# Routed-row padding stores and SP step order at the hand-over to the expert loop, both layers

A Trainium2 kernel in raw Bass, reviewed for correctness before it was run.

## The reference

~~~python
import numpy as np
import jax
import jax.numpy as jnp
def _softmax(x, axis=-1):
    return jax.nn.softmax(x, axis=axis)
def _gelu(x):
    return jax.nn.gelu(x, approximate=True)
def _silu(x):
    return jax.nn.silu(x)
def _sigmoid(x):
    return jax.nn.sigmoid(x)
def _layernorm(x, axis=-1, eps=1e-05):
    m = jnp.mean(x, axis=axis, keepdims=True)
    v = jnp.var(x, axis=axis, keepdims=True)
    return (x - m) / jnp.sqrt(v + eps)
def _scatter_add(tgt, idx, src, axis=0):
    return tgt.at[idx].add(src)
def _segment_sum(src, seg, n):
    return jax.ops.segment_sum(src, seg, n)
kernel_name = 'mk_hybrid_d1_jaxref_r8_5054dd'
def setup_inputs(seed: int=0):
    np.random.seed(seed)
    _w = jnp.asarray
    def _L0_attn_a_setup():
        import jax, jax.numpy as jnp
        import numpy as np
        NUM_HEADS = 16
        BLOCK_SIZE = 64
        key = jax.random.key(seed)
        ks = jax.random.split(key, 4)
        B, S, D = (4, 1024, 128)
        x = jax.random.normal(ks[0], (B, S, D), dtype=jnp.float32)
        Wq = jax.random.normal(ks[1], (D, D), dtype=jnp.float32) * 0.02
        Wk = jax.random.normal(ks[2], (D, D), dtype=jnp.float32) * 0.02
        Wv = jax.random.normal(ks[3], (D, D), dtype=jnp.float32) * 0.02
        bq = jnp.zeros((D,), dtype=jnp.float32)
        bk = jnp.zeros((D,), dtype=jnp.float32)
        bv = jnp.zeros((D,), dtype=jnp.float32)
        return {'x': x, 'Wq': Wq, 'bq': bq, 'Wk': Wk, 'bk': bk, 'Wv': Wv, 'bv': bv}
    _L0_attn_a_in = _L0_attn_a_setup()
    def _L0_attn_b_setup():
        import jax, jax.numpy as jnp
        import numpy as np
        H = 16
        def _toroidal_bias(S, dtype):
            eye = jnp.eye(S, dtype=dtype)
            return eye + jnp.roll(eye, 1, axis=1) + jnp.roll(eye, -1, axis=1)
        key = jax.random.key(seed)
        ks = jax.random.split(key, 7)
        E = 128
        S, B = (256, 2)
        sc = 0.02
        return {'x': jax.random.normal(ks[0], (S, B, E), dtype=jnp.float32), 'w_tor': jax.random.normal(ks[1], (E, E), dtype=jnp.float32) * sc, 'b_tor': jax.random.normal(ks[2], (E,), dtype=jnp.float32) * sc, 'in_proj_w': jax.random.normal(ks[3], (3 * E, E), dtype=jnp.float32) * sc, 'in_proj_b': jax.random.normal(ks[4], (3 * E,), dtype=jnp.float32) * sc, 'out_w': jax.random.normal(ks[5], (E, E), dtype=jnp.float32) * sc, 'out_b': jax.random.normal(ks[6], (E,), dtype=jnp.float32) * sc}
    _L0_attn_b_in = _L0_attn_b_setup()
    def _L0_ffn_setup():
        import jax, jax.numpy as jnp
        import numpy as np
        D_MODEL = 128
        HIDDEN = 512
        NUM_EXPERTS = 8
        TOP_K = 2
        DEPTH = 12
        DEPTH_SCALE = 1.0 / np.sqrt(DEPTH)
        key = jax.random.key(seed)
        k_x, k_r, k_g, k_u, k_d = jax.random.split(key, 5)
        s_in = 1.0 / np.sqrt(D_MODEL)
        s_hid = 1.0 / np.sqrt(HIDDEN)
        return {'x': jax.random.normal(k_x, (2, 256, D_MODEL), dtype=jnp.float32), 'Wr': jax.random.normal(k_r, (D_MODEL, NUM_EXPERTS), dtype=jnp.float32) * s_in, 'Wg': jax.random.normal(k_g, (NUM_EXPERTS, D_MODEL, HIDDEN), dtype=jnp.float32) * s_in, 'Wu': jax.random.normal(k_u, (NUM_EXPERTS, D_MODEL, HIDDEN), dtype=jnp.float32) * s_in, 'Wd': jax.random.normal(k_d, (NUM_EXPERTS, HIDDEN, D_MODEL), dtype=jnp.float32) * s_hid}
    _L0_ffn_in = _L0_ffn_setup()
    _d = {'L0_attn_a_x': _L0_attn_a_in['x'], 'L0_attn_a_Wq': _L0_attn_a_in['Wq'], 'L0_attn_a_bq': _L0_attn_a_in['bq'], 'L0_attn_a_Wk': _L0_attn_a_in['Wk'], 'L0_attn_a_bk': _L0_attn_a_in['bk'], 'L0_attn_a_Wv': _L0_attn_a_in['Wv'], 'L0_attn_a_bv': _L0_attn_a_in['bv'], 'L0_attn_b_w_tor': _L0_attn_b_in['w_tor'], 'L0_attn_b_b_tor': _L0_attn_b_in['b_tor'], 'L0_attn_b_in_proj_w': _L0_attn_b_in['in_proj_w'], 'L0_attn_b_in_proj_b': _L0_attn_b_in['in_proj_b'], 'L0_attn_b_out_w': _L0_attn_b_in['out_w'], 'L0_attn_b_out_b': _L0_attn_b_in['out_b'], 'L0_ffn_Wr': _L0_ffn_in['Wr'], 'L0_ffn_Wg': _L0_ffn_in['Wg'], 'L0_ffn_Wu': _L0_ffn_in['Wu'], 'L0_ffn_Wd': _L0_ffn_in['Wd']}
    _x0 = _d['L0_attn_a_x']
    _d['L0_attn_a_x'] = jax.random.normal(jax.random.fold_in(jax.random.key(seed), 1), (16, 256, 128), dtype=_x0.dtype)
    del _x0
    return _d
def reference(L0_attn_a_x, L0_attn_a_Wq, L0_attn_a_bq, L0_attn_a_Wk, L0_attn_a_bk, L0_attn_a_Wv, L0_attn_a_bv, L0_attn_b_w_tor, L0_attn_b_b_tor, L0_attn_b_in_proj_w, L0_attn_b_in_proj_b, L0_attn_b_out_w, L0_attn_b_out_b, L0_ffn_Wr, L0_ffn_Wg, L0_ffn_Wu, L0_ffn_Wd):
    def _L0_attn_a_ref(x, Wq, bq, Wk, bk, Wv, bv):
        import jax, jax.numpy as jnp
        import numpy as np
        NUM_HEADS = 16
        BLOCK_SIZE = 64
        B, S, D = x.shape
        H, bs = (NUM_HEADS, BLOCK_SIZE)
        d = D // H
        nb = S // bs
        q = (x @ Wq + bq).reshape(B, nb, bs, H, d)
        k = (x @ Wk + bk).reshape(B, nb, bs, H, d)
        v = (x @ Wv + bv).reshape(B, nb, bs, H, d)
        scale = 1.0 / jnp.sqrt(jnp.asarray(d, dtype=x.dtype))
        scores = jnp.einsum('bnihd,bnjhd->bnhij', q, k) * scale
        attn = jax.nn.softmax(scores, axis=-1)
        out = jnp.einsum('bnhij,bnjhd->bnihd', attn, v)
        return out.reshape(B, S, D)
    def _L0_attn_b_ref(x, w_tor, b_tor, in_proj_w, in_proj_b, out_w, out_b):
        import jax, jax.numpy as jnp
        import numpy as np
        H = 16
        def _toroidal_bias(S, dtype):
            eye = jnp.eye(S, dtype=dtype)
            return eye + jnp.roll(eye, 1, axis=1) + jnp.roll(eye, -1, axis=1)
        S, B, E = x.shape
        hd = E // H
        scale = 1.0 / jnp.sqrt(jnp.asarray(hd, dtype=x.dtype))
        xt = x @ w_tor.T + b_tor
        qkv = xt @ in_proj_w.T + in_proj_b
        q, k, v = jnp.split(qkv, 3, axis=-1)
        def to_heads(t):
            return t.reshape(S, B, H, hd).transpose(1, 2, 0, 3)
        q, k, v = (to_heads(q), to_heads(k), to_heads(v))
        bias = _toroidal_bias(S, x.dtype)
        scores = jnp.einsum('bhqd,bhkd->bhqk', q * scale, k) + bias
        attn = jax.nn.softmax(scores, axis=-1)
        o = jnp.einsum('bhqk,bhkd->bhqd', attn, v)
        o = o.transpose(2, 0, 1, 3).reshape(S, B, E)
        return o @ out_w.T + out_b
    def _L0_ffn_ref(x, Wr, Wg, Wu, Wd):
        import jax, jax.numpy as jnp
        import numpy as np
        D_MODEL = 128
        HIDDEN = 512
        NUM_EXPERTS = 8
        TOP_K = 2
        DEPTH = 12
        DEPTH_SCALE = 1.0 / np.sqrt(DEPTH)
        B, T, C = x.shape
        flat_x = x.reshape(-1, C)
        logits = flat_x @ Wr
        top_vals, top_idx = jax.lax.top_k(logits, TOP_K)
        rw = jax.nn.softmax(top_vals.astype(jnp.float32), axis=-1).astype(x.dtype)
        combine = jnp.sum(rw[..., None] * jax.nn.one_hot(top_idx, NUM_EXPERTS, dtype=x.dtype), axis=1)
        g = jnp.einsum('nc,ech->neh', flat_x, Wg)
        u = jnp.einsum('nc,ech->neh', flat_x, Wu)
        h = jax.nn.silu(g) * u
        eo = jnp.einsum('neh,ehc->nec', h, Wd) * DEPTH_SCALE
        out = jnp.einsum('ne,nec->nc', combine, eo)
        return out.reshape(B, T, C)
    x = L0_attn_a_x
    x = x + _L0_attn_a_ref(_layernorm(x, axis=-1), L0_attn_a_Wq, L0_attn_a_bq, L0_attn_a_Wk, L0_attn_a_bk, L0_attn_a_Wv, L0_attn_a_bv)
    x = x + _L0_ffn_ref(_layernorm(x, axis=-1), L0_ffn_Wr, L0_ffn_Wg, L0_ffn_Wu, L0_ffn_Wd)
    x = x + _L0_attn_b_ref(_layernorm(x, axis=-1), L0_attn_b_w_tor, L0_attn_b_b_tor, L0_attn_b_in_proj_w, L0_attn_b_in_proj_b, L0_attn_b_out_w, L0_attn_b_out_b)
    x = x + _L0_ffn_ref(_layernorm(x, axis=-1), L0_ffn_Wr, L0_ffn_Wg, L0_ffn_Wu, L0_ffn_Wd)
    return x
_drawn_inputs = setup_inputs
def setup_inputs(seed=0):
    import zlib
    import numpy as np
    out = dict(_drawn_inputs(seed))
    spreads = {'L0_attn_a_bq': (0.0, 0.8), 'L0_attn_a_bk': (0.0, 2.0), 'L0_attn_a_bv': (0.0, 0.1)}
    factors = {'L0_attn_a_Wq': 8.0,
     'L0_attn_a_Wk': 8.0,
     'L0_attn_b_w_tor': 8.0,
     'L0_attn_b_b_tor': 8.0,
     'L0_attn_b_in_proj_w': 8.0,
     'L0_attn_b_in_proj_b': 8.0,
     'L0_attn_b_out_w': 7.375,
     'L0_attn_b_out_b': 8.0}
    for name, (base, spread) in spreads.items():
        noise = np.random.default_rng([zlib.crc32(name.encode()), seed]).standard_normal(out[name].shape)
        drawn = base * np.exp(spread * noise) if base else spread * noise
        out[name] = jnp.asarray(drawn.astype(out[name].dtype))
    for name, factor in factors.items():
        out[name] = (out[name] * factor).astype(out[name].dtype)
    return out
~~~

## The kernel before

This version passed the check below.

Parts that the change does not touch are left out, as marked.

~~~python
from contextlib import ExitStack
import numpy as np
import concourse.bass as bass
from concourse import mybir
F32 = mybir.dt.float32
F32R = mybir.dt.float32r
BF16 = mybir.dt.bfloat16
I32 = mybir.dt.int32
U32 = mybir.dt.uint32
ALU = mybir.AluOpType
ACT = mybir.ActivationFunctionType
X = mybir.AxisListType.X
P = 128
ROWS, POSITIONS, D = 16, 256, 128
TOKENS = ROWS * POSITIONS
TILES = TOKENS // P
HEADS, HD = 16, 8
SCALE = 1.0 / float(np.sqrt(np.float32(HD)))
EPS = 1e-5
BATCH = 4
TB = BATCH * P
QUADS = TILES // BATCH
PAIRS = TILES // 2
EXPERTS, HIDDEN, TOPK = 8, 512, 2
CHUNKS = HIDDEN // P
DEPTH_SCALE = float(1.0 / np.sqrt(12))
WIDE = 2 * P
REGION = TOKENS + WIDE
STEPS = 39
BEHIND = 2
SPARE = STEPS - TOPK * TOKENS // WIDE
AHEAD = 8
COUNTED = 4
REGION_ROWS = EXPERTS * REGION + SPARE * WIDE
C_IDENT, C_UPPER, C_BIAS, C_EYE, C_EXPERT, C_BASE, C_STEP, C_ROOT, C_TOKEN, C_OUT, C_TAIL, C_HEAD, C_AFTER, C_END = (int(x) for x in np.cumsum(
    [0, P, P, 32, 32, EXPERTS, EXPERTS, STEPS, 1, TILES, TILES, 2, 4, STEPS]))
ROW = D + 6
def constants():
# ... lines 39 to 48 left out
    c[:, C_EXPERT:C_BASE] = np.arange(EXPERTS)
    c[:, C_BASE:C_STEP] = np.arange(EXPERTS) * REGION
    c[:, C_STEP:C_ROOT] = np.arange(STEPS)
    c[:, C_ROOT] = -0.5
# ... lines 53 to 67 left out
def settle(k, eng):
    eng.sem_inc(k.idle, 1)
def loop(eng, step, start, first, unroll, passes, end):
    for t in range(start, first):
        step(t, t)
    if passes:
        with eng.Fori(0, passes) as i:
            for v in range(unroll):
                step(i * unroll + (first + v), first + v)
    for t in range(first + unroll * passes, end):
        step(t, t)
class Kernel:
    pass
def allocate(nc, ctx):
    k = Kernel()
    k.nc = nc
    def sb(name, shape, dt=F32):
        return ctx.enter_context(nc.sbuf_tensor(name, shape, dt))
    k.idle = ctx.enter_context(nc.semaphore("idle"))
    k.used = []
    k.clearing = set()
    def sem(name, late=False):
        num = next(n for n in nc.free_semaphores if late or n not in k.clearing)
        k.used.append(nc.alloc_semaphore(name, num=num))
        return k.used[-1]
    k.sem = sem
    k.wide = [ctx.enter_context(nc.psum_tensor(f"wide{i}", [P, 1024], F32)) for i in range(4)]
    k.bank = [k.wide[i // 2][:, i % 2 * 512:(i % 2 + 1) * 512] for i in range(8)]
    k.stream = sb("stream", [P, TILES, ROW])
    k.const = sb("const", [P, C_END])
    k.ident = k.const[:, C_IDENT:C_UPPER]
    k.upper = sb("upper", [P, P], BF16)
    k.ones = sb("ones", [P, P], BF16)
    k.tails = sb("tails", [P, 2, ROW])
    k.step_expert = sb("step_expert", [P, STEPS])
    k.table = sb("table", [1, STEPS + BEHIND, 3], I32)
# ... lines 104 to 117 left out
def opening(k, d, sb, room):
# ... lines 119 to 125 left out
    TORUS, Q, K, V = 2, 3, 4, 5
# ... lines 127 to 137 left out
    LOADS, MAPS = 2, 4
# ... lines 139 to 154 left out
    def sp_spare(sp):
        sp.wait_ge(staged, 2)
        for j in range(SPARE):
            sp.dma_start(d.routed[EXPERTS * REGION + j * WIDE:EXPERTS * REGION + (j + 1) * WIDE, :].rearrange("(b p) c -> p b c", p=P),
                             k.tails[:, :, :]).then_inc(cleared, 16)
    def act_loads(act):
        for c in range(2):
# ... lines 162 to 177 left out
    def dve_stage(dve):
        for empty in (k.tails,):
            nc.vector.memset(empty[:, :, 0:D], 0.0)
            nc.vector.memset(empty[:, :, D + 1], -1.0)
            last = nc.vector.memset(empty[:, :, D + 2:ROW], 0.0)
        last.then_inc(staged, 1)
        nc.vector.memset(k.offset[:, :], 0.0)
# ... lines 185 to 191 left out
    def dve_copies(dve):
# ... lines 193 to 197 left out
        dve.wait_ge(staged, 1)
        nc.vector.tensor_copy(k.tails[:, :, D], k.const[:, C_TAIL:C_HEAD]).then_inc(staged, 1)
    def dve_fold(dve):
        dve.wait_ge(folded, 1)
# ... lines 202 to 236 left out
def crossed(ap, n, tiles):
    return ap.rearrange("(s b m t) c -> m b s (t c)", s=ROWS, b=8, t=tiles)[bass.ds(n, 1)].rearrange("m b s x -> (m b) s x")
def first_steps(k, dve, r, ps, part):
    nc = k.nc
# ... lines 241 to 251 left out
    elif part == 3:
        nc.vector.tensor_scalar(r.first_jump[:, :], r.first_f[:, :], -float(WIDE), float(REGION), ALU.mult, ALU.add)
        nc.vector.tensor_tensor_scan(r.first_upto[:, :], r.first_f[:, :], k.tails[:, 0, 0:EXPERTS], 0.0, ALU.add, ALU.add)\
            .then_inc(r.first_sem, 1)
    elif part == 4:
# ... lines 257 to 274 left out
    else:
        nc.vector.scalar_tensor_tensor(k.table[:, 0:AHEAD, 0], steps[0:1, :], float(WIDE), r.first_row[0:1, :], ALU.mult, ALU.add)\
            .then_inc(r.first_sem, 1)
def last_steps(k, dve, r, ps, part):
# ... lines 279 to 286 left out
    if part == 1:
        nc.vector.memset(r.capped, 0.0)
        nc.vector.tensor_scalar(r.base[:, :], r.taken_ahead[:, 0:1], float(WIDE), -float(WIDE * AHEAD), ALU.mult, ALU.add)
        nc.vector.tensor_scalar(r.tiles_i[:, :], r.count_i[:, :], WIDE - 1, None, ALU.add).then_inc(r.table_sem, 1)
    elif part == 2:
        nc.vector.tensor_scalar(r.tiles_i[:, :], r.tiles_i[:, :], 8, None, ALU.arith_shift_right).then_inc(r.table_sem, 1)
# ... lines 293 to 297 left out
    elif part == 5:
        nc.vector.tensor_scalar(r.jump[:, :], r.jump[:, :], -float(WIDE), float(REGION), ALU.mult, ALU.add)
        nc.vector.tensor_tensor_scan(r.upto[:, :], r.tiles_f[:, :], k.tails[:, 0, 0:EXPERTS], float(AHEAD), ALU.add, ALU.add)\
            .then_inc(r.table_sem, 1)
    elif part == 6:
# ... lines 303 to 316 left out
    elif part == 10:
        nc.vector.scalar_tensor_tensor(r.row_f[:, :], steps, float(WIDE), r.row_f[:, :], ALU.mult, ALU.add).then_inc(r.table_sem, 1)
    else:
        nc.vector.tensor_scalar(k.table[:, AHEAD:STEPS, 0], r.row_f[0:1, :], r.base[0:1, 0:1], None, ALU.add).then_inc(r.table_sem, 1)
LAST_PARTS = 12
FIRST_PARTS = 9
# ... lines 323 to 326 left out
def joined_experts(k, d, layer, sb, kz, xT, table_sem):
# ... lines 328 to 338 left out
    PASSES = (STEPS - AHEAD) // 4
    spare_x, spare_y = ((4, 5), (7, 6))[layer]
    psG, psU = (k.bank[0], k.bank[2]), (k.bank[1], k.bank[3])
    psY = k.bank[spare_y][:, 0:2 * D]
    psX = k.bank[spare_x][:, 0:WIDE]
    rows = [sb(f"moe_rows{u}", [P, 2, ROW]) for u in range(2)]
    place = [sb(f"moe_place{u}", [P, 2], U32) for u in range(2)]
    out = [sb(f"moe_out{u}", [P, 2, D]) for u in range(2)]
    hi = [sb(f"moe_hi{u}", [P, WIDE], F32R) for u in range(2)]
    lo = [sb(f"moe_lo{u}", [P, WIDE], F32R) for u in range(2)]
    other = [sb(f"moe_other{v}", [P, 2]) for v in range(4)]
    weight = [sb(f"moe_weight{v}", [P, 2]) for v in range(4)]
# ... lines 351 to 353 left out
    hid = [kz[:, 2 * u:2 * u + 2, :].rearrange("p a c -> p (a c)") for u in range(2)]
    def sp_step(n, s):
        sp = k.nc.sync
        row = sp.value_load(k.table[0:1, bass.ds(n, 1), 0:1].rearrange("p a c -> p (a c)"), min_val=0, max_val=REGION_ROWS - WIDE)
        if s >= 2:
            weighed.before(sp, n, 2)
            settle(k, sp)
        u = s % 2
        sp.dma_start(rows[u][:, :, :], d.routed[bass.ds(row, WIDE), :].rearrange("(b p) c -> p b c", p=P)).then_inc(loaded[u], 16)
    def sp_rest(sp):
        loop(sp, sp_step, AHEAD, AHEAD, 4, PASSES, STEPS)
    def pool_step(n, s):
        pool = nc.gpsimd
        u = s % 2
        out_ready.wait(pool, n)
        if s >= 3:
            upto = pool.value_load(k.table[0:1, bass.ds(n, 1), 2:3].rearrange("p a c -> p (a c)"), min_val=32, max_val=32 * STEPS)
            pool.wait_ge(landed[1 - u], upto)
        elif s:
            pool.wait_ge(landed[1 - u], 32)
        settle(k, pool)
        for b in range(2):
            pool.indirect_dma_start(total[:, :], bass.IndirectOffsetOnAxis(ap=place[u][:, b:b + 1], axis=0),
                                    out[u][:, b, :], None, bounds_check=TOKENS - 1, oob_is_err=False,
                                    compute_op=ALU.add).then_inc(landed[u], 16)
# ... lines 379 to 392 left out
    def expert_of(eng, n):
        both = eng.value_load(k.table[0:1, bass.ds(n, 1), 1:2].rearrange("p a c -> p (a c)"), min_val=0, max_val=EXPERTS * EXPERTS - 1)
        return both % EXPERTS
    def half_of(e, j, h):
        return k.wgu[:, bass.ds(e, 1), j, :, h * WIDE:(h + 1) * WIDE].rearrange("p a b c -> p (a b) c")
    def hold_gate(e, h):
        settle(k, nc.scalar)
        nc.scalar.activation(held[:, 0, :, h * WIDE:(h + 1) * WIDE], half_of(e, 0, h), ACT.Copy).then_inc(gate_there.sem, 1)
    def hold_up(e, h):
        settle(k, nc.vector)
        nc.vector.tensor_copy(held[:, 1, :, h * WIDE:(h + 1) * WIDE], half_of(e, 1, h)).then_inc(up_there.sem, 1)
    def first_gates():
        e = expert_of(nc.scalar, 0)
# ... lines 406 to 411 left out
    def experts_of(n):
        both = nc.tensor.value_load(k.table[0:1, bass.ds(n, 1), 1:2].rearrange("p a c -> p (a c)"),
                                    min_val=0, max_val=EXPERTS * EXPERTS - 1)
        return both // EXPERTS
    def up(n, s, h):
# ... lines 417 to 424 left out
        for j, (ps, done) in enumerate(((psG[h], gated), (psU[h], upped))):
            for i in range(2):
                at = (2 * h + i) * P
                for x, part, first, final in ((hi, 0, True, False), (lo, 0, False, False), (hi, 1, False, True)):
                    last = nc.tensor.matmul(ps[:, i * WIDE:(i + 1) * WIDE],
                                            held[:, j, part, at:at + P], x[u][:, :],
                                            start=first, stop=final)
            last.then_inc(done.sem, 1)
    def down(n, s, e):
# ... lines 434 to 437 left out
        for b in range(2):
            for c in range(CHUNKS):
                last = nc.tensor.matmul(psY[:, b * D:(b + 1) * D], hid[u][:, c * WIDE + b * P:c * WIDE + (b + 1) * P],
                                        k.wd[:, bass.ds(e, 1), c, :].rearrange("p a c -> p (a c)"),
                                        start=c == 0, stop=c == CHUNKS - 1)
        last.then_inc(downed.sem, 1)
# ... lines 444 to 504 left out
    def halve(n, s):
# ... lines 506 to 512 left out
        settle(k, dve)
        nc.vector.scalar_tensor_tensor(other[v][:, :], rows[u][:, :, D + 1], k.step_expert[:, bass.ds(n, 1)],
                                       rows[u][:, :, D + 3], ALU.not_equal, ALU.mult)
        nc.vector.tensor_copy(token[v][:, :], rows[u][:, :, D]).then_inc(placed.sem, 1)
        placed.wait(dve, n)
        nc.vector.tensor_tensor(weight[v][:, :], other[v][:, :], rows[u][:, :, D + 2], ALU.add).then_inc(weighed.sem, 1)
    def make_hidden(n, s, h, e=None):
        upped.wait(nc.vector, n, h + 1)
        glowing.wait(nc.vector, n, h + 1)
        nc.vector.tensor_tensor(hid[s % 2][:, h * 2 * WIDE:(h + 1) * 2 * WIDE], psU[h][:, :], glow[h][:, :], ALU.mult)\
            .then_inc(hidden.sem, 1)
        if e is not None:
# ... lines 525 to 551 left out
    def dve_rest(dve):
# ... lines 553 to 559 left out
        loop(dve, dve_step, AHEAD, AHEAD, 4, PASSES, STEPS + 1)
    m.sp_step, m.sp_rest, m.pool_step, m.pool_rest = sp_step, sp_rest, pool_step, pool_rest
    m.low, m.first_gates, m.first_ups, m.act_both, m.make_both, m.expert_of = low, first_gates, first_ups, act_both, make_both, expert_of
    m.pe_start, m.turn, m.up_half, m.down_alone, m.pe_step, m.pe_rest = pe_start, turn, up, down_alone, pe_step, pe_rest
# ... lines 564 to 567 left out
def first_layer(k, d):
    nc = k.nc
    tag = "la"
    BLK = 64
# ... lines 572 to 574 left out
    scored, peaked, shifted, flat, risen, mixed, mixed_copied, flipped, inverted, divided, based, summed = counted(
        k, tag, "scored", "peaked", "shifted", "flat", "risen", "mixed", "mixed_copied", "flipped",
        "inverted", "divided", "based", "summed")
    (stat2, moments2, rooted2, part_rooted2, turned2, copied2, logits, taken, topped, indexed, hot_there, picked,
     seen_there, ranked, spotted, placed) = counted(
        k, tag, "stat2", "moments2", "rooted2", "part_rooted2", "turned2", "copied2", "logits", "taken", "topped",
        "indexed", "hot", "picked", "seen", "ranked", "spotted", "placed")
    (staged0, staged1, staged2, staged3, weights_high, weights_low, wd_loaded, sent, kept, tails, totals, table_sem, gap, gap_scaled, risen2, cleared,
     o_cleared, weighed, sent_first, kept_first, totals_first, first_sem, warmed) = counted(
        k, tag, "staged0", "staged1", "staged2", "staged3", "weights_high", "weights_low", "wd_loaded", "sent", "kept", "tails", "totals", "table",
        "gap", "gap_scaled", "risen2", "cleared", "o_cleared", "weighed", "sent_first", "kept_first", "totals_first", "first", "warmed")
    staged = (staged0, staged1, staged2, staged3)
    psS = k.wide[0:2]
    psP, psO, psX = k.bank[4:6], k.bank[6], k.bank[7]
    EARLY = {-4: (0,), -2: (1,), -1: (2, 3), 1: (4, 5), 2: (6, 7)}
    with ExitStack() as ctx:
        sb = lambda name, shape, dt=F32: ctx.enter_context(nc.sbuf_tensor(f"{tag}_{name}", shape, dt))
        two = lambda name, shape, dt=F32: [sb(f"{name}{u}", shape, dt) for u in range(2)]
        each = lambda name, shape: [sb(f"{name}{c}", shape) for c in range(QUADS)]
        stats, mom, root_in, rstd, nmr = (each(x, s) for x, s in (
            ("stats", [P, BATCH, 6]), ("mom", [P, BATCH, 2]), ("root_in", [P, 2, BATCH]), ("rstd", [P, BATCH]), ("nmr", [P, BATCH])))
        stats2, mom2, root_in2 = (two(x, s) for x, s in (
            ("stats2", [P, BATCH, 6]), ("mom2", [P, BATCH, 2]), ("root_in2", [P, 2, BATCH])))
        norm = sb("norm", [P, BATCH, D])
        x2T = sb("x2T", [P, TB])
        xT, qT = two("xT", [P, TB]), sb("qT", [P, TB])
        kz = two("kz", [P, 4, TB])
        stand = two("stand", [P, BATCH, 2, 8, 2 * (HD + 1)])
        prob = two("prob", [P, 2, 2 * TB])
        probT = [[[sb(f"probT{u}{gp}{w}", [P, TB]) for w in range(2)] for gp in range(2)] for u in range(2)]
        most = two("most", [P, HEADS])
        side = sb("side", [P, TB])
        inv = sb("inv", [P, 2 * HEADS])
        mix = two("mix", [P, 2, D])
        logit = sb("logit", [P, BATCH, EXPERTS])
        top = two("top", [P, BATCH, 8])
        index = sb("index", [P, BATCH, 8], U32)
        hot = two("hot", [P, BATCH, TOPK, EXPERTS])
        both = two("both", [P, BATCH + 1, EXPERTS], BF16)
        spot = sb("spot", [P, BATCH, TOPK, EXPERTS])
        place = sb("place", [P, TILES, TOPK], U32)
        less, rise, total = (two(x, [P, BATCH]) for x in ("less", "rise", "total"))
        stage = [sb(f"stage{u}", [P, HIDDEN]) for u in range(4)]
        r = Kernel()
        r.totals, r.table_sem = totals, table_sem
        r.totals_first, r.first_sem = totals_first, first_sem
        r.row_f, r.capped = side[:, 0:STEPS - AHEAD], side[0:1, TB // 2:TB // 2 + STEPS + 2 * BEHIND]
        r.other = side[0:1, P:P + STEPS - AHEAD]
        r.first_i, r.first_row, r.first_past = sb("first_i", [P, EXPERTS], I32), sb("first_row", [P, AHEAD]), sb("first_past", [P, AHEAD, EXPERTS])
        r.first_f, r.first_jump, r.first_upto = (sb(x, [P, EXPERTS]) for x in ("first_f", "first_jump", "first_upto"))
        r.clipped, r.taken_ahead = sb("clipped", [P, EXPERTS + 1]), sb("taken_ahead", [P, EXPERTS + 1])
        r.first_other, r.first_capped, r.base = sb("first_other", [1, AHEAD - 1]), sb("first_capped", [1, AHEAD + BEHIND]), sb("base", [P, 1])
        r.count_i, r.tiles_i = sb("count_i", [P, EXPERTS], I32), sb("tiles_i", [P, EXPERTS], I32)
        r.tiles_f, r.upto, r.jump = (sb(x, [P, EXPERTS]) for x in ("tiles_f", "upto", "jump"))
        r.past = prob[0][:, 0, 0:(STEPS - AHEAD) * EXPERTS].rearrange("p (s e) -> p s e", e=EXPERTS)
        m = joined_experts(k, d, 0, sb, kz[0], xT, table_sem)
        o = opening(k, d, sb, prob[1])
        block = ctx.enter_context(nc.Block(no_gpsimd_drain=True))
        @block.sync
        def _(sp):
            def weight(s):
                if s >= 4:
                    sp.wait_ge(weights_low, s - 3)
                sp.dma_start(stage[s % 4][:, :], (d.wg, d.wu)[s % 2][s // 2, :, :]).then_inc(staged[s % 4], 16)
            def keep(c):
                sp.wait_ge(summed, 2 * c + 2)
                sp.dma_start(d.kept[c * TB:(c + 1) * TB, :].rearrange("(t p) c -> p t c", p=P),
                             k.stream[:, c * BATCH:(c + 1) * BATCH, 0:D]).then_inc(kept_first if c < COUNTED else kept, 16)
            def tail(e):
                end = sp.value_load(r.count_i[0:1, e:e + 1], min_val=0, max_val=TOKENS)
                sp.dma_start(d.routed[bass.ds(end + e * REGION, WIDE), :].rearrange("(b p) c -> p b c", p=P), k.tails[:, :, :]).then_inc(tails, 16)
            o.sp_loads(sp)
            o.sp_spare(sp)
            for s in range(4):
                weight(s)
            for p in range(2 * QUADS - 2):
                c = p // 2
                if 2 * p + 4 < 2 * EXPERTS:
                    weight(2 * p + 4)
                    weight(2 * p + 5)
                if p < EXPERTS:
                    sp.dma_start(k.wd[:, p, :, :], d.wd[p, :, :].rearrange("(j p) c -> p j c", p=P)).then_inc(wd_loaded, 16)
                if p % 2 and 0 <= c - 1 < QUADS:
                    keep(c - 1)
            sp.wait_ge(first_sem, FIRST_PARTS)
            sp.wait_ge(sent_first, 16 * TOPK * BATCH * COUNTED)
            m.sp_step(0, 0)
            m.sp_step(1, 1)
            keep(QUADS - 2)
            m.sp_step(2, 2)
            keep(QUADS - 1)
            m.sp_step(3, 3)
            m.sp_step(4, 4)
            sp.wait_ge(table_sem, 1)
            for n in range(5, AHEAD):
                tail(2 * n - 10)
                tail(2 * n - 9)
                m.sp_step(n, n)
            tail(EXPERTS - 2)
            tail(EXPERTS - 1)
            sp.wait_ge(table_sem, LAST_PARTS)
            sp.wait_ge(sent, 16 * TOPK * BATCH * (QUADS - COUNTED))
            sp.wait_ge(tails, 16 * EXPERTS)
            sp.wait_ge(o.cleared, 16 * SPARE)
            m.sp_rest(sp)
        @block.gpsimd
        def _(pool):
            def empty_stand():
                for u in range(2):
                    last = nc.gpsimd.memset(stand[u][:, :, :, :, :], 0.0)
                last.then_inc(cleared, 1)
            def root1(c):
                pool.wait_ge(moments, c + 1)
                nc.gpsimd.tensor_scalar(root_in[c][:, 0, :], mom[c][:, :, 1], EPS, None, ALU.add)
                nc.gpsimd.tensor_scalar(root_in[c][:, 1, :], mom[c][:, :, 0], -1.0, None, ALU.mult).then_inc(part_rooted, 1)
                pool.wait_ge(part_rooted, 2 * c + 1)
                nc.gpsimd.tensor_tensor(rstd[c][:, :], root_in[c][:, 0, :], k.const[:, C_ROOT:C_TOKEN].to_broadcast([P, BATCH]),
                                        ALU.pow).then_inc(part_rooted, 1)
                pool.wait_ge(part_rooted, 2 * c + 2)
                nc.gpsimd.tensor_tensor(nmr[c][:, :], root_in[c][:, 1, :], rstd[c][:, :], ALU.mult).then_inc(rooted, 1)
            def root2(c):
                u = c % 2
                pool.wait_ge(moments2, c + 1)
                rows = k.stream[:, c * BATCH:(c + 1) * BATCH, :]
                nc.gpsimd.tensor_scalar(root_in2[u][:, 0, :], mom2[u][:, :, 1], EPS, None, ALU.add)
                nc.gpsimd.tensor_scalar(root_in2[u][:, 1, :], mom2[u][:, :, 0], -1.0, None, ALU.mult).then_inc(part_rooted2, 1)
                pool.wait_ge(part_rooted2, 2 * c + 1)
                nc.gpsimd.tensor_tensor(rows[:, :, D + 4], root_in2[u][:, 0, :], k.const[:, C_ROOT:C_TOKEN].to_broadcast([P, BATCH]),
                                        ALU.pow).then_inc(part_rooted2, 1)
                pool.wait_ge(part_rooted2, 2 * c + 2)
                nc.gpsimd.tensor_tensor(rows[:, :, D + 5], root_in2[u][:, 1, :], rows[:, :, D + 4], ALU.mult).then_inc(rooted2, 1)
            def bias_values(c):
                if c == 0:
                    pool.wait_ge(o.mapped_there, 16 * o.MAPS)
                pool.wait_ge(normed, c + 1)
                tile = k.stream[:, c * BATCH:(c + 1) * BATCH, 0:D]
                nc.gpsimd.tensor_tensor(tile, tile, k.rows[:, :].unsqueeze(1).to_broadcast([P, BATCH, D]), ALU.add)\
                    .then_inc(based, 1)
            def weight_low(s):
                pool.wait_ge(weights_high, s + 1)
                to = k.wgu[:, s // 2, s % 2, :, :]
                nc.gpsimd.tensor_tensor(to[:, 1, :], stage[s % 4][:, :], to[:, 0, :].bitcast(F32), ALU.subtract)\
                    .then_inc(weights_low, 1)
            def dispatch(t):
                if t % BATCH == 0:
                    pool.wait_ge(placed, t // BATCH + 1)
                for j in range(TOPK):
                    pool.indirect_dma_start(d.routed[:, :], bass.IndirectOffsetOnAxis(ap=place[:, t, j:j + 1], axis=0),
                                            k.stream[:, t, :], None).then_inc(sent_first if t < BATCH * COUNTED else sent, 16)
            pool.wait_ge(o.const_there, 16)
            for p in range(-4, 2 * QUADS - 1):
                c = p // 2
                for q in EARLY.get(p, ()):
                    root1(q)
                if p == -4:
                    empty_stand()
                if p % 2 == 0:
                    for t in range((c - 3) * BATCH + 2, (c - 3) * BATCH + 4):
                        if 0 <= t < TILES:
                            dispatch(t)
                else:
                    if 0 <= c + 2 < QUADS:
                        bias_values(c + 2)
                    for t in range((c - 2) * BATCH, (c - 2) * BATCH + 2):
                        if 0 <= t < TILES:
                            dispatch(t)
                    if 0 <= c - 1 < QUADS:
                        root2(c - 1)
                if 0 <= p + 1 < EXPERTS:
                    weight_low(2 * p + 2)
# ... lines 745 to 968 left out
        def _(dve):
# ... lines 970 to 1092 left out
            FIRST = 2 * (COUNTED + 2) + 1
# ... lines 1094 to 1332 left out
def second_layer(k, d):
    nc = k.nc
    tag = "lb"
    BLK = 32
# ... lines 1337 to 1341 left out
        "inverted", "divided")
    back, back_copied, mapped, summed, cleared, o_cleared, based = counted(
        k, tag, "back", "back_copied", "mapped", "summed", "cleared", "o_cleared", "based")
    (stat2, moments2, rooted2, aggregated2, normed2, turned2, copied2, logits, taken, topped, indexed, hot_there, picked,
     seen_there, ranked, spotted, placed, gap, risen2, weighed) = counted_late(
        k, tag, "stat2", "moments2", "rooted2", "aggregated2", "normed2", "turned2", "copied2", "logits", "taken", "topped",
        "indexed", "hot", "picked", "seen", "ranked", "spotted", "placed", "gap", "risen2", "weighed")
    sent, tails, totals, table_sem, gap_scaled, sent_first, based_first, totals_first, first_sem = counted_late(
        k, tag, "sent", "tails", "totals", "table", "gap_scaled", "sent_first", "based_first", "totals_first", "first")
    loaded = counted(k, tag, *(f"loaded{c}" for c in range(QUADS)))
    psS = k.wide[0:2]
    psP, psO, psX = k.bank[4:6], k.bank[6], k.bank[7]
    with ExitStack() as ctx:
        sb = lambda name, shape, dt=F32: ctx.enter_context(nc.sbuf_tensor(f"{tag}_{name}", shape, dt))
        two = lambda name, shape, dt=F32: [sb(f"{name}{u}", shape, dt) for u in range(2)]
        kept = sb("kept", [P, QUADS, BATCH, D])
        stats, mom, root_in, rstd, nmr = (two(x, s) for x, s in (
            ("stats", [P, BATCH, 6]), ("mom", [P, BATCH, 2]), ("root_in", [P, 2, BATCH]), ("rstd", [P, BATCH]), ("nmr", [P, BATCH])))
        stats2, mom2, root_in2 = (two(x, s) for x, s in (
            ("stats2", [P, BATCH, 6]), ("mom2", [P, BATCH, 2]), ("root_in2", [P, BATCH])))
        norm = sb("norm", [P, BATCH, D])
        xT, qT = two("xT", [P, TB]), sb("qT", [P, TB])
        x2T = sb("x2T", [P, TB])
        kz = two("kz", [P, 4, TB])
        stand = two("stand", [P, BATCH, 4, 4, 4 * (HD + 1)])
        prob = sb("prob", [P, 2, 2 * TB])
        probT00, probT10, probT11 = (sb(f"probT{x}", [P, TB]) for x in ("00", "10", "11"))
        probT01 = two("probT01", [P, TB])
        most = two("most", [P, 2 * HEADS])
        side = sb("side", [P, TB])
        inv = sb("inv", [P, 2 * HEADS])
        mix = sb("mix", [P, BATCH, D])
        mixT = x2T
        logit = sb("logit", [P, BATCH, EXPERTS])
        top = two("top", [P, BATCH, 8])
        index = sb("index", [P, BATCH, 8], U32)
        hot = two("hot", [P, BATCH, TOPK, EXPERTS])
        both = two("both", [P, BATCH + 1, EXPERTS], BF16)
        spot = sb("spot", [P, BATCH, TOPK, EXPERTS])
        place = sb("place", [P, TILES, TOPK], U32)
        less, rise, total = (two(x, [P, BATCH]) for x in ("less", "rise", "total"))
        r = Kernel()
        r.totals, r.table_sem = totals, table_sem
        r.totals_first, r.first_sem = totals_first, first_sem
        r.row_f, r.capped = side[:, 0:STEPS - AHEAD], side[0:1, TB // 2:TB // 2 + STEPS + 2 * BEHIND]
        r.other = side[0:1, P:P + STEPS - AHEAD]
        r.first_i, r.first_row, r.first_past = sb("first_i", [P, EXPERTS], I32), sb("first_row", [P, AHEAD]), sb("first_past", [P, AHEAD, EXPERTS])
        r.first_f, r.first_jump, r.first_upto = (sb(x, [P, EXPERTS]) for x in ("first_f", "first_jump", "first_upto"))
        r.clipped, r.taken_ahead = sb("clipped", [P, EXPERTS + 1]), sb("taken_ahead", [P, EXPERTS + 1])
        r.first_other, r.first_capped, r.base = sb("first_other", [1, AHEAD - 1]), sb("first_capped", [1, AHEAD + BEHIND]), sb("base", [P, 1])
        r.count_i, r.tiles_i = sb("count_i", [P, EXPERTS], I32), sb("tiles_i", [P, EXPERTS], I32)
        r.tiles_f, r.upto, r.jump = (sb(x, [P, EXPERTS]) for x in ("tiles_f", "upto", "jump"))
        r.past = prob[:, 0, 0:(STEPS - AHEAD) * EXPERTS].rearrange("p (s e) -> p s e", e=EXPERTS)
        m = joined_experts(k, d, 1, sb, kz[0], xT, table_sem)
        block = ctx.enter_context(nc.Block(no_gpsimd_drain=True))
        def probT(c, gp, w):
            if w == 0:
                return (probT00, probT10)[gp]
            return probT11 if gp else probT01[c % 2]
        @block.sync
        def _(sp):
            for c in range(QUADS):
                sp.dma_start(kept[:, c, :, :].rearrange("p t c -> p (t c)"), crossed(d.kept, c, BATCH)).then_inc(loaded[c], 16)
            def store(c):
                sp.wait_ge(summed, c + 1)
                for t in range(BATCH):
                    sp.dma_start(crossed(d.out, c, BATCH)[:, :, t * D:(t + 1) * D], k.stream[:, c * BATCH + t, 0:D])\
                        .then_inc(based_first if c < COUNTED else based, 16)
            def tail(e):
                end = sp.value_load(r.count_i[0:1, e:e + 1], min_val=0, max_val=TOKENS)
                sp.dma_start(d.routed[bass.ds(end + e * REGION, WIDE), :].rearrange("(b p) c -> p b c", p=P), k.tails[:, :, :]).then_inc(tails, 16)
            for c in range(QUADS - 2):
                store(c)
            sp.wait_ge(first_sem, FIRST_PARTS)
            sp.wait_ge(sent_first, 16 * TOPK * BATCH * COUNTED)
            m.sp_step(0, 0)
            m.sp_step(1, 1)
            store(QUADS - 2)
            m.sp_step(2, 2)
            store(QUADS - 1)
            m.sp_step(3, 3)
            m.sp_step(4, 4)
            sp.wait_ge(table_sem, 1)
            for n in range(5, AHEAD):
                tail(2 * n - 10)
                tail(2 * n - 9)
                m.sp_step(n, n)
            tail(EXPERTS - 2)
            tail(EXPERTS - 1)
            sp.wait_ge(table_sem, LAST_PARTS)
            sp.wait_ge(sent, 16 * TOPK * BATCH * (QUADS - COUNTED))
            sp.wait_ge(tails, 16 * EXPERTS)
            m.sp_rest(sp)
        @block.gpsimd
        def _(pool):
            for u in range(2):
                last = nc.gpsimd.memset(stand[u][:, :, :, :, :], 0.0)
            last.then_inc(cleared, 1)
            pool.wait_ge(cleared, 1)
            def root1(c):
                u = c % 2
                pool.wait_ge(moments, c + 1)
                nc.gpsimd.tensor_scalar(root_in[u][:, 0, :], mom[u][:, :, 1], EPS, None, ALU.add)
                nc.gpsimd.tensor_scalar(root_in[u][:, 1, :], mom[u][:, :, 0], -1.0, None, ALU.mult).then_inc(part_rooted, 1)
                pool.wait_ge(part_rooted, 2 * c + 1)
                if c >= 2:
                    pool.wait_ge(normed, c - 1)
                nc.gpsimd.tensor_tensor(rstd[u][:, :], root_in[u][:, 0, :], k.const[:, C_ROOT:C_TOKEN].to_broadcast([P, BATCH]),
                                        ALU.pow).then_inc(part_rooted, 1)
                pool.wait_ge(part_rooted, 2 * c + 2)
                nc.gpsimd.tensor_tensor(nmr[u][:, :], root_in[u][:, 1, :], rstd[u][:, :], ALU.mult).then_inc(rooted, 1)
            def root2(c):
                u = c % 2
                pool.wait_ge(moments2, c + 1)
                nc.gpsimd.tensor_tensor(k.stream[:, c * BATCH:(c + 1) * BATCH, D + 4], root_in2[u][:, :],
                                        k.const[:, C_ROOT:C_TOKEN].to_broadcast([P, BATCH]), ALU.pow).then_inc(rooted2, 1)
            def dispatch(t):
                c = t // BATCH
                if t % BATCH == 0:
                    pool.wait_ge(placed, c + 1)
                elif t % BATCH < 3:
                    pace, count = ((q_ready, min(c + 6, QUADS)), (v_ready, min(c + 5, QUADS)))[t % BATCH - 1]
                    pool.wait_ge(pace, count)
                else:
                    pool.wait_ge(scored, min(2 * c + 11, 2 * QUADS))
                for j in range(TOPK):
                    pool.indirect_dma_start(d.routed[:, :], bass.IndirectOffsetOnAxis(ap=place[:, t, j:j + 1], axis=0),
                                            k.stream[:, t, :], None).then_inc(sent_first if c < COUNTED else sent, 16)
            for c in range(-7, QUADS - 2):
                if c + 7 < QUADS:
                    root1(c + 7)
                if c == 0:
                    root2(0)
                if c >= 0:
                    dispatch(c * BATCH)
                    if c + 1 < QUADS:
                        root2(c + 1)
                    dispatch(c * BATCH + 1)
                    dispatch(c * BATCH + 2)
                    dispatch(c * BATCH + 3)
            dispatch(24)
            dispatch(25)
            root2(QUADS - 1)
            dispatch(26)
            dispatch(27)
            pool.wait_ge(based_first, 16 * BATCH * COUNTED)
            m.pool_step(0, 0)
            for t in range(28, TILES):
                dispatch(t)
            for n in range(1, AHEAD - 2):
                m.pool_step(n, n)
            pool.wait_ge(based, 16 * BATCH * (QUADS - COUNTED))
            pool.wait_ge(table_sem, LAST_PARTS)
            m.pool_rest(pool)
        @block.tensor
        def _(pe):
            def keep_warm(times):
                for _ in range(times):
                    nc.tensor.matmul(psS[1][:, 0:TB].rearrange("p (t c) -> p t c", c=P), k.ones[:, :],
# ... lines 1501 to 2113 left out
_P = "L0_attn_a_", "L0_attn_b_", "L0_ffn_"
def kernel(**inputs):
# ... lines 2116 to 2120 left out
    E_ = D
# ... lines 2122 to 2136 left out
    for name, v in given.items():
        v = _np.ascontiguousarray(v)
        arrays[f"in_{name}"] = v
        ap[name] = nc.dram_tensor(f"in_{name}", v.shape, _mybir.dt.from_np(v.dtype), kind="ExternalInput").ap()
    d.x, d.w_split, d.wout, d.wr, d.cols, d.rows = (ap[n] for n in ("x", "w_split", "wout", "wr", "cols", "rows"))
    d.wv, d.wg, d.wu, d.wd, d.const = ap["wv"], ap["wg"], ap["wu"], ap["wd"], ap["const"]
    scratch = lambda name, shape, dt: nc.dram_tensor(name, shape, dt).ap()
    d.routed = scratch("routed", (REGION_ROWS, ROW), F32)
    d.kept = scratch("kept", (TOKENS, D), F32)
    d.out = nc.dram_tensor("out", (TOKENS, D), _mybir.dt.float32, kind="ExternalOutput").ap()
# ... lines 2147 to 2150 left out
~~~

## The change

The SP queue closes each expert's region of `d.routed` with 256 padding rows, so that the last partial tile of an expert can be read at full width. The change stores only the six control columns `D:ROW` of those rows, because a padding row's sentinel token and zero weight already keep its result out of the sum. This cuts each tail from 134 floats a row to 6. It also issues expert step 5 before the wait on `table_sem`, so that its row load is not held behind the tails, and groups the tails four at a time, before step 6 and before step 7.

~~~diff
--- before.py
+++ after.py
@@ -641,9 +641,9 @@
                 sp.dma_start(d.kept[c * TB:(c + 1) * TB, :].rearrange("(t p) c -> p t c", p=P),
                              k.stream[:, c * BATCH:(c + 1) * BATCH, 0:D]).then_inc(kept_first if c < COUNTED else kept, 16)
             def tail(e):
                 end = sp.value_load(r.count_i[0:1, e:e + 1], min_val=0, max_val=TOKENS)
-                sp.dma_start(d.routed[bass.ds(end + e * REGION, WIDE), :].rearrange("(b p) c -> p b c", p=P), k.tails[:, :, :]).then_inc(tails, 16)
+                sp.dma_start(d.routed[bass.ds(end + e * REGION, WIDE), D:ROW].rearrange("(b p) c -> p b c", p=P), k.tails[:, :, D:ROW]).then_inc(tails, 16)
             o.sp_loads(sp)
             o.sp_spare(sp)
             for s in range(4):
                 weight(s)
@@ -664,15 +664,16 @@
             m.sp_step(2, 2)
             keep(QUADS - 1)
             m.sp_step(3, 3)
             m.sp_step(4, 4)
+            m.sp_step(5, 5)
             sp.wait_ge(table_sem, 1)
-            for n in range(5, AHEAD):
-                tail(2 * n - 10)
-                tail(2 * n - 9)
-                m.sp_step(n, n)
-            tail(EXPERTS - 2)
-            tail(EXPERTS - 1)
+            for e in range(4):
+                tail(e)
+            m.sp_step(6, 6)
+            for e in range(4, EXPERTS):
+                tail(e)
+            m.sp_step(7, 7)
             sp.wait_ge(table_sem, LAST_PARTS)
             sp.wait_ge(sent, 16 * TOPK * BATCH * (QUADS - COUNTED))
             sp.wait_ge(tails, 16 * EXPERTS)
             sp.wait_ge(o.cleared, 16 * SPARE)
@@ -1408,9 +1409,9 @@
                     sp.dma_start(crossed(d.out, c, BATCH)[:, :, t * D:(t + 1) * D], k.stream[:, c * BATCH + t, 0:D])\
                         .then_inc(based_first if c < COUNTED else based, 16)
             def tail(e):
                 end = sp.value_load(r.count_i[0:1, e:e + 1], min_val=0, max_val=TOKENS)
-                sp.dma_start(d.routed[bass.ds(end + e * REGION, WIDE), :].rearrange("(b p) c -> p b c", p=P), k.tails[:, :, :]).then_inc(tails, 16)
+                sp.dma_start(d.routed[bass.ds(end + e * REGION, WIDE), D:ROW].rearrange("(b p) c -> p b c", p=P), k.tails[:, :, D:ROW]).then_inc(tails, 16)
             for c in range(QUADS - 2):
                 store(c)
             sp.wait_ge(first_sem, FIRST_PARTS)
             sp.wait_ge(sent_first, 16 * TOPK * BATCH * COUNTED)
@@ -1420,15 +1421,16 @@
             m.sp_step(2, 2)
             store(QUADS - 1)
             m.sp_step(3, 3)
             m.sp_step(4, 4)
+            m.sp_step(5, 5)
             sp.wait_ge(table_sem, 1)
-            for n in range(5, AHEAD):
-                tail(2 * n - 10)
-                tail(2 * n - 9)
-                m.sp_step(n, n)
-            tail(EXPERTS - 2)
-            tail(EXPERTS - 1)
+            for e in range(4):
+                tail(e)
+            m.sp_step(6, 6)
+            for e in range(4, EXPERTS):
+                tail(e)
+            m.sp_step(7, 7)
             sp.wait_ge(table_sem, LAST_PARTS)
             sp.wait_ge(sent, 16 * TOPK * BATCH * (QUADS - COUNTED))
             sp.wait_ge(tails, 16 * EXPERTS)
             m.sp_rest(sp)
~~~

## The check

The check is the build for the chip, then a run in the instruction-level simulator with its race detector on. The run must end, and the outputs must be finite and agree with the reference within bounds. The ways it can end:

A. it passes
B. a data race: two accesses to the same memory (SBUF, PSUM or DRAM) that nothing orders, a PSUM bank conflict among them
C. a semaphore race: a wait that different increments can meet, or an increment or clear that is not ordered with a wait and can change what the wait sees
D. deadlock or hang: instructions wait on each other for ever, whether the build finds the cycle, the simulator stops, or the run times out
E. NaN or inf turns up in an output or on the way
F. wrong values: finite, but they differ from the reference by more than the check allows
G. a read of memory that was never written or still holds another tile's data, or an access out of bounds
H. the build refuses the kernel: no space, an operand or instruction that the hardware rules do not allow, or a check of the builder such as low-precision accumulation
I. the chip stops the program with an error

## The review, before the run

**Contents of the padding rows (highest risk).** `d.routed` is a DRAM scratch tensor with no input behind it. In the code shown, its writers are:
- the dispatch scatters, which write whole rows below each expert's count;
- `sp_spare`, which writes whole rows but only from `EXPERTS * REGION` upward;
- `tail(e)`, which writes 256 rows from the expert's count.

After the change `tail` writes `d.routed[..., D:ROW]` from `k.tails[:, :, D:ROW]`. Nothing visible writes columns `0:D` of those rows any more. The memset `empty[:, :, 0:D]` to 0.0 now reaches only the spare rows.

The reader did not change. `sp_step` still loads `d.routed[bass.ds(row, WIDE), :]`, all 134 columns of 256 rows. Suppose an expert has 1000 rows. It takes four tiles, and the fourth covers rows 768 to 1023. Rows 1000 to 1023 then have valid control columns and 128 unwritten floats each. A count that is an exact multiple of 256 for all eight experts is not to be expected. In layer one the scratch is fresh, so the simulator supplies NaN there.

Do the zeros in the control columns hide it? Columns `D+2` to `D+5` are 0, so the weight is 0, and so are the stored scale and shift. NaN times 0 is still NaN. The sentinel in column `D` appears to act only at the scatter (`bounds_check=TOKENS - 1, oob_is_err=False`). By then the row has passed through the transpose into `psX`, `hi`/`lo`, both up matmuls, the activation, `hid`, `psY` and `out`.

In the up and down matmuls the NaN would stay in its own token column or row. If the transpose is computed as a product with the identity, it would spread to the other tokens of that 128-row block. Its code is hidden. Even without spreading, NaN appears in intermediate tiles on the way. In layer two some stale finite layer-one rows may lie underneath, but layer one comes first.

**Early steps and missing tails.** Steps 0 to 7 should use only full tiles from the first four quads. There are 2048 tokens × 2 = 4096 assignments, and remainders take at most 8 × 255 = 2040. At least 2056 rows remain in full tiles, so at least nine full tiles exist and AHEAD = 8 fits. These steps need no padding. The unwritten columns are first reached in `m.sp_rest`.

**Step 5 before `table_sem`.** It reads `k.table` entry 5. That entry lies in `0:AHEAD`, written by `first_steps` and covered by `sp.wait_ge(first_sem, FIRST_PARTS)`. The reuse of `rows[1]` is guarded by `weighed.before(sp, n, 2)`, as for steps 2 to 4. Safe.

**Deadlock.** Step 5 needs step 3 weighed, and the load for step 3 is issued earlier on SP. No visible wait outside SP is on `tails`. Steps 6 and 7 need steps 4 and 5, both already issued. No cycle found.

**Counts.** Eight tails still add 16 each, against `sp.wait_ge(tails, 16 * EXPERTS)`. Steps 0 to 7 are each issued once, and `loaded[u]` alternates as before. `count_i` is still read only after `table_sem >= 1`.

**Races in DRAM.** Tail rows start at the final count. Dispatched rows lie below it, and REGION = TOKENS + 256 keeps each tail inside its own expert. The later reads wait for `tails`, `sent` and, in layer one, `o.cleared`. Safe.

**Shapes and build.** Both sides are [128, 2, 6] fp32 with a contiguous last dimension. A 24-byte run is below the 512-byte line-rate size in the Trainium skill's "DMA: Bandwidth & Descriptors". That costs speed, not legality.

**Least trust:** the `D:ROW` slice in `tail`, set against the full-width read in `sp_step`. The remaining doubt is how the failure is named: the cause is an unwritten read, and the visible symptom is NaN.

A 0.14, B 0.03, C 0.01, D 0.03, E 0.56, F 0.02, G 0.19, H 0.01, I 0.01

Forecast: E.

## The result

The version produced NaN or inf.

~~~text
NonfiniteError: routed has 2048 nan elements, 5.970149253731343%
~~~

## The repair

A later version passed the same check. Against the failing version:

~~~diff
--- before.py
+++ after.py
@@ -636,19 +636,19 @@
                 if s >= 4:
                     sp.wait_ge(weights_low, s - 3)
                 sp.dma_start(stage[s % 4][:, :], (d.wg, d.wu)[s % 2][s // 2, :, :]).then_inc(staged[s % 4], 16)
             def keep(c):
                 sp.wait_ge(summed, 2 * c + 2)
                 sp.dma_start(d.kept[c * TB:(c + 1) * TB, :].rearrange("(t p) c -> p t c", p=P),
                              k.stream[:, c * BATCH:(c + 1) * BATCH, 0:D]).then_inc(kept_first if c < COUNTED else kept, 16)
             def tail(e):
                 end = sp.value_load(r.count_i[0:1, e:e + 1], min_val=0, max_val=TOKENS)
-                sp.dma_start(d.routed[bass.ds(end + e * REGION, WIDE), D:ROW].rearrange("(b p) c -> p b c", p=P), k.tails[:, :, D:ROW]).then_inc(tails, 16)
+                sp.dma_start(d.routed[bass.ds(end + e * REGION, WIDE), :].rearrange("(b p) c -> p b c", p=P), k.tails[:, :, :]).then_inc(tails, 16)
             o.sp_loads(sp)
             o.sp_spare(sp)
             for s in range(4):
                 weight(s)
             for p in range(2 * QUADS - 2):
                 c = p // 2
                 if 2 * p + 4 < 2 * EXPERTS:
                     weight(2 * p + 4)
                     weight(2 * p + 5)
@@ -661,24 +661,26 @@
             m.sp_step(0, 0)
             m.sp_step(1, 1)
             keep(QUADS - 2)
             m.sp_step(2, 2)
             keep(QUADS - 1)
             m.sp_step(3, 3)
             m.sp_step(4, 4)
             m.sp_step(5, 5)
             sp.wait_ge(table_sem, 1)
-            for e in range(4):
-                tail(e)
+            tail(0)
+            tail(1)
             m.sp_step(6, 6)
+            tail(2)
+            tail(3)
+            m.sp_step(7, 7)
             for e in range(4, EXPERTS):
                 tail(e)
-            m.sp_step(7, 7)
             sp.wait_ge(table_sem, LAST_PARTS)
             sp.wait_ge(sent, 16 * TOPK * BATCH * (QUADS - COUNTED))
             sp.wait_ge(tails, 16 * EXPERTS)
             sp.wait_ge(o.cleared, 16 * SPARE)
             m.sp_rest(sp)
         @block.gpsimd
         def _(pool):
             def empty_stand():
                 for u in range(2):
@@ -1404,38 +1406,40 @@
             for c in range(QUADS):
                 sp.dma_start(kept[:, c, :, :].rearrange("p t c -> p (t c)"), crossed(d.kept, c, BATCH)).then_inc(loaded[c], 16)
             def store(c):
                 sp.wait_ge(summed, c + 1)
                 for t in range(BATCH):
                     sp.dma_start(crossed(d.out, c, BATCH)[:, :, t * D:(t + 1) * D], k.stream[:, c * BATCH + t, 0:D])\
                         .then_inc(based_first if c < COUNTED else based, 16)
             def tail(e):
                 end = sp.value_load(r.count_i[0:1, e:e + 1], min_val=0, max_val=TOKENS)
-                sp.dma_start(d.routed[bass.ds(end + e * REGION, WIDE), D:ROW].rearrange("(b p) c -> p b c", p=P), k.tails[:, :, D:ROW]).then_inc(tails, 16)
+                sp.dma_start(d.routed[bass.ds(end + e * REGION, WIDE), :].rearrange("(b p) c -> p b c", p=P), k.tails[:, :, :]).then_inc(tails, 16)
             for c in range(QUADS - 2):
                 store(c)
             sp.wait_ge(first_sem, FIRST_PARTS)
             sp.wait_ge(sent_first, 16 * TOPK * BATCH * COUNTED)
             m.sp_step(0, 0)
             m.sp_step(1, 1)
             store(QUADS - 2)
             m.sp_step(2, 2)
             store(QUADS - 1)
             m.sp_step(3, 3)
             m.sp_step(4, 4)
             m.sp_step(5, 5)
             sp.wait_ge(table_sem, 1)
-            for e in range(4):
-                tail(e)
+            tail(0)
+            tail(1)
             m.sp_step(6, 6)
+            tail(2)
+            tail(3)
+            m.sp_step(7, 7)
             for e in range(4, EXPERTS):
                 tail(e)
-            m.sp_step(7, 7)
             sp.wait_ge(table_sem, LAST_PARTS)
             sp.wait_ge(sent, 16 * TOPK * BATCH * (QUADS - COUNTED))
             sp.wait_ge(tails, 16 * EXPERTS)
             m.sp_rest(sp)
         @block.gpsimd
         def _(pool):
             for u in range(2):
                 last = nc.gpsimd.memset(stand[u][:, :, :, :, :], 0.0)
             last.then_inc(cleared, 1)
~~~

## Which parts matter

Each of these was run through the same check:

- the repair without its part at lines 670 to 675 (from `for e in range(4):`) of the failing version: passed the check
- the repair without its part at lines 1427 to 1432 (from `for e in range(4):`) of the failing version: passed the check
- only the part of the repair at lines 645 to 645 (from `sp.dma_start(d.routed[bass.ds(end + e * REGION, WIDE), D:ROW].rearrang`) of the failing version: produced NaN or inf, as before
- only the part of the repair at lines 670 to 675 (from `for e in range(4):`) of the failing version: produced NaN or inf, as before
- only the part of the repair at lines 1413 to 1413 (from `sp.dma_start(d.routed[bass.ds(end + e * REGION, WIDE), D:ROW].rearrang`) of the failing version: produced NaN or inf, as before
- only the part of the repair at lines 1427 to 1432 (from `for e in range(4):`) of the failing version: produced NaN or inf, as before

## Why

**The fault.** Each layer's `tail(e)` was narrowed to write only `d.routed[bass.ds(end + e * REGION, WIDE), D:ROW]` from `k.tails[:, :, D:ROW]`. The reader was left at full width. `sp_step` still loads `d.routed[bass.ds(row, WIDE), :]`, which is 256 rows of `ROW = D + 6` = 134 columns.

Above an expert's count, no other line shown writes columns `0:D` in that expert's region. Dispatch scatters whole rows below the count, and `sp_spare` starts at `EXPERTS * REGION`. `d.routed` is a scratch tensor with no input behind it. The simulator fills memory that was never written with NaN.

**The arithmetic of the message.** 2048 elements at 5.970149253731343% makes 34304 elements in the access, and 256 × 134 = 34304. That is exactly one `sp_step` load. A narrowed tail moves 256 × 6 = 1536 elements and one dispatch scatter moves 128 × 134 = 17152, so neither fits.

The NaN part is 2048 = 16 × 128. This fits 16 padding rows, each with all 128 data columns unwritten and its six control columns valid. It points to the last tile of an expert whose count leaves 240 rows in that tile.

**The order of events.** Steps 0 to 7 use full tiles of the first four quads. Those quads give 4096 assignments with remainders of at most 8 × 255 = 2040, so at least nine full tiles exist. The padding is therefore first read in `m.sp_rest`. Before that, SP passes `sp.wait_ge(tails, 16 * EXPERTS)`, so the tails had landed. They had simply not written the data columns.

**What the repair does.** The parts at lines 645 and 1413 restore the whole row, `:` and `k.tails[:, :, :]`. The zeros from `nc.vector.memset(empty[:, :, 0:D], 0.0)` reach the padding again, so every column that the load reads has been written. This is a cure, because the tail again writes every column of the padding rows that the load reads.

The runs show that both lines are needed:
- Line 645 alone still gave NaN, so the second layer fails by itself.
- Line 1413 alone still gave NaN, so the first layer does too.

**What has nothing to do with it.** The regrouped tails and steps (lines 670 to 675 and 1427 to 1432) did not help alone. Leaving either one out of the repair still passed. Leaving out both at once was not run. The early `m.sp_step(5, 5)` stays in the repaired version.

**Not settled.** The message names no layer, expert or step. With line 645 alone, layer one had left finite rows up to 256 past its own counts. The likely reading is that some layer-two last tile reached beyond them, but no counts are printed.

## On a chip

Possibly: the loads would bring whatever the scratch memory held into the padding rows, and nothing shown says what that is. By the code, finite leftovers meet the zero weights and the sentinel token, while NaN or inf bits survive a multiplication by zero. The Trainium skill's page "TensorE: Matmul & The Clock Gate" describes a TensorE transpose as a matmul against the identity, so such bits might also reach real tokens of the same block, but the transpose code is left out above and nothing was run on a chip.

## The review in hindsight

The review was right. The deciding step was to set the narrowed write against the unchanged reader: "`sp_step` still loads `d.routed[bass.ds(row, WIDE), :]`, all 134 columns of 256 rows." It also listed the writers of `d.routed` in the code shown and found none for columns `0:D` of the padding rows. Its remark that zero weights do not remove NaN closed the author-side argument for the change. Its full-tile count placed the first bad read in `m.sp_rest`.

One step was sound but turned out not to be needed. The review followed the NaN through the transpose, the matmuls and `out` to ask whether the zeros in the control columns hide it. The tool's message names `routed` and its element count fits one load, so the run stopped at the load itself.

The remark that "some stale finite layer-one rows may lie underneath" in layer two was fair, but it was left open whether they suffice. The run with only line 645 repaired shows that they do not.

## What to carry to other kernels

When a store is narrowed to some columns, compare it with every load of the same rows: each column that is still loaded needs another writer. A zero weight or a sentinel index on a padding row does not make its other columns safe to leave unwritten, since they are read before they are masked. Where the same edit is made in two layers, check each alone; finite leftovers of the first layer did not protect the second here.
